# A change to a kernel

A Trainium2 kernel in Tile. Each change is traced through the code before it is run; then its result is given, and at the end why.

## The inputs

The reference program's inputs, by name, type and shape:

~~~text
L0_attn_src: float32 [4, 1024, 128]
L0_attn_ln1_g: float32 [128]
L0_attn_ln1_b: float32 [128]
L0_attn_ln2_g: float32 [128]
L0_attn_ln2_b: float32 [128]
L0_attn_W1: float32 [128, 512]
L0_attn_b1: float32 [512]
L0_attn_W2: float32 [512, 128]
L0_attn_b2: float32 [128]
L0_ffn_gate_w: float32 [8, 128]
L0_ffn_w1: float32 [8, 512, 128]
L0_ffn_b1: float32 [8, 512]
L0_ffn_w2: float32 [8, 128, 512]
L0_ffn_b2: float32 [8, 128]
L0_ffn_sw1: float32 [512, 128]
L0_ffn_sb1: float32 [512]
L0_ffn_sw2: float32 [128, 512]
L0_ffn_sb2: float32 [128]
L0_c: float32 [4, 128]
L0_wmod: float32 [128, 768]
~~~

## The kernel

This version passes the check below. Lines that stand in the diff are not repeated here, as marked.

~~~python
from contextlib import ExitStack
import concourse.bass as bass
import concourse.tile as tile
from concourse import mybir
from concourse._compat import with_exitstack
from concourse.masks import make_identity
F32 = mybir.dt.float32
BF16 = mybir.dt.bfloat16
AF = mybir.ActivationFunctionType
ALU = mybir.AluOpType
AX = mybir.AxisListType
P = 128
D = 128
B, S = 4, 1024
H, DH = 16, 8
W = 32
QT_N = 64
F = 512
NF = F // P
E = 8
BT = 4
TPB = S // P
NT = B * TPB
NBLK = NT // BT
EPS = 1e-5
MASKED = -1e9
@with_exitstack
def adaln_layer(
    ctx: ExitStack,
    tc: tile.TileContext,
    x,
    ln1_g,
    ln1_b,
    ln2_g,
    ln2_b,
    ffw1,
    ffb1,
    ffw2,
    ffb2,
    gate_t,
    w1_t,
    b1_t,
    w2_t,
    b2,
    c_t,
    wmod,
    out,
):
    nc = tc.nc
    cp = ctx.enter_context(tc.tile_pool(name="const", bufs=1))
    def const(name, shape, dtype=F32):
        return cp.tile(shape, dtype, tag=name, name=name)
    xr = const("xr", [P, NT, D])
    x_v = x.rearrange("b (t p) d -> b p t d", p=P)
    out_v = out.rearrange("b (t p) d -> b p t d", p=P)
    def load_x(b):
        nc.sync.dma_start(xr[:, b * TPB : (b + 1) * TPB, :], x_v[b])
    ct = const("ct", [P, B])
    nc.sync.dma_start(ct, c_t)
    wm = const("wm", [P, 6 * D])
    nc.sync.dma_start(wm, wmod)
    load_x(0)
    vecs = {}
    for name, src in (("g1", ln1_g), ("b1", ln1_b), ("g2", ln2_g), ("b2", ln2_b)):
        vecs[name] = const(f"ln_{name}", [P, D])
        nc.sync.dma_start(vecs[name], src.partition_broadcast(P))
    f1 = const("f1", [P, F])
    nc.sync.dma_start(f1, ffw1)
    f2 = const("f2", [P, NF, D])
    nc.sync.dma_start(f2, ffw2.rearrange("(c p) d -> p c d", p=P))
    fb1 = const("fb1", [P, NF])
    nc.sync.dma_start(fb1, ffb1)
    fb2 = const("fb2", [P, D])
    nc.sync.dma_start(fb2, ffb2.partition_broadcast(P))
    gate = const("gate", [P, E])
    nc.sync.dma_start(gate, gate_t)
    for b in range(1, B):
        load_x(b)
    b1e = const("b1e", [P, E + 1, NF])
    nc.sync.dma_start(b1e, b1_t)
    b2e = const("b2e", [E + 1, D])
    nc.sync.dma_start(b2e, b2)
    w1e = const("w1e", [P, E + 1, F])
    w2e = const("w2e", [P, E + 1, NF, D])
    for e in (E, *range(E)):
        nc.sync.dma_start(w1e[:, e, :], w1_t[e])
        nc.sync.dma_start(w2e[:, e, :, :], w2_t[e].rearrange("(c p) d -> p c d", p=P))
# ... lines 88 to 102 stand in the diff
        nc.gpsimd.memset(ml, 0.0)
        for qi, d in enumerate(starts):
            for sign in (1, -1):
                nc.gpsimd.affine_select(
                    out=ml[:, qi, :], in_=ml[:, qi, :], pattern=[[-sign, QT_N]],
# ... lines 108 to 146 stand in the diff
            nc.vector.bn_aggr(mv[:, t, :], st[:, t, :])
        nc.gpsimd.tensor_scalar(rs, mv[:, :, 1], EPS, None, ALU.add)
        nc.gpsimd.tensor_tensor(rs, rs, nhalf, ALU.pow)
        for t in range(BT):
# ... lines 151 to 465 stand in the diff
                nc.tensor.matmul(
                    py[:, t, :], lhsT=hg[:, c, cols], rhs=w2e[:, e, c, :],
                    start=c == 0, stop=c == NF - 1 and not shared,
                )
            if shared:
                nc.tensor.matmul(py[:, t, :], lhsT=wt[:, cols], rhs=b2e, start=False, stop=True)
        if shared:
            nc.vector.tensor_copy(acc, py)
            return
        for t in range(BT):
            nc.vector.scalar_tensor_tensor(
                acc[:, t, :], py[:, t, :], we[:, m * BT + t, e : e + 1], acc[:, t, :],
                ALU.mult, ALU.add,
            )
        if e == E - 1:
            b, half = divmod(m, TPB // BT)
            xs = xr[:, m * BT : (m + 1) * BT, :]
# ... lines 483 to 496 stand in the diff
    from concourse.bass_utils import run_bass_kernel_spmd
    a = {k: np.asarray(v) for k, v in inputs.items()}
    attn = lambda k: a["L0_attn_" + k]
    ffn = lambda k: a["L0_ffn_" + k]
    rows = lambda v: v.reshape(-1, NF, P).transpose(2, 0, 1)
    given = {
        "x": attn("src"),
        "ln1_g": attn("ln1_g"),
        "ln1_b": attn("ln1_b"),
        "ln2_g": attn("ln2_g"),
        "ln2_b": attn("ln2_b"),
        "ffw1": attn("W1"),
        "ffb1": attn("b1").reshape(NF, P).T,
        "ffw2": attn("W2"),
        "ffb2": attn("b2"),
        "gate_t": ffn("gate_w").T,
        "w1_t": np.concatenate([ffn("w1"), ffn("sw1")[None]]).transpose(0, 2, 1),
        "b1_t": rows(np.concatenate([ffn("b1"), ffn("sb1")[None]])),
        "w2_t": np.concatenate([ffn("w2"), ffn("sw2")[None]]).transpose(0, 2, 1),
        "b2": np.concatenate([ffn("b2"), ffn("sb2")[None]]),
        "c_t": a["L0_c"].T,
        "wmod": a["L0_wmod"],
    }
    nc = bacc.Bacc("TRN2", target_bir_lowering=False, num_devices=1)
    arrays, args = {}, []
    for name, v in given.items():
        v = np.ascontiguousarray(v)
        arrays[f"in_{name}"] = v
        args.append(
            nc.dram_tensor(f"in_{name}", v.shape, mybir.dt.from_np(v.dtype), kind="ExternalInput").ap()
        )
    args.append(nc.dram_tensor("out_0", (B, S, D), F32, kind="ExternalOutput").ap())
    with tile.TileContext(nc) as tc:
        adaln_layer(tc, *args)
    r = run_bass_kernel_spmd(nc, [arrays], core_ids=[0])
    return r.results[0]["out_0"]
~~~

## The check

Each version is built for the chip and then run in the instruction-level simulator with its race detector on. The run must end, and the outputs must be finite and agree with the reference within bounds. A version can fail by a data race, a semaphore race, a deadlock, NaN or inf, wrong values, a read of memory that it has not written, or a refusal by the build. The simulator fills memory that was never written with NaN and refuses most reads of bytes that still belong to an earlier tile. Tile gives a tile its slot at its first write; tiles of one tag take their slots in the order in which the code first writes them, while other ready work may be reordered; a deadlock over slots is found when the kernel is built. The race detector takes semaphore waits and drains, with what follows from them, as order. Queue order serves between TensorE's matmuls and transposes, except in the row-tile case below; on another engine it does not order a compute instruction's write after an earlier compute instruction's read, whatever the distance. It also counts as data races, when nothing orders them, two engines on one PSUM bank and 32-partition quadrant, reads included; two matmuls from different row tiles of one tiling mode into one bank and quadrant; and two Pool instructions in which different Q7 cores both read or both write the same 16 partitions, the cores being counted from each operand's start partition. A wait on an engine's compute instruction covers its earlier compute instructions. Most reads of SBUF or PSUM bytes last written under another tensor's name are refused, padding included.

## Change 1, to the kernel above

~~~diff
--- before.py
+++ after.py
@@ -88,15 +88,14 @@
     ident = const("ident", [P, P])
     make_identity(nc, ident)
     identb = const("identb", [P, P], BF16)
-    nc.vector.tensor_copy(identb, ident)
+    nc.scalar.copy(identb, ident)
     nhalf = const("nhalf", [P, BT])
     nc.gpsimd.memset(nhalf, -0.5)
-    tri = const("tri", [P, E, E])
-    nc.gpsimd.memset(tri, 1.0)
-    nc.gpsimd.affine_select(
-        out=tri, in_=tri, pattern=[[1, E], [-1, E]], compare_op=ALU.is_gt,
-        fill=0.0, base=0, channel_multiplier=0,
-    )
+    v9s = [const(f"v9{i}", [P, TPB, H, DH + 1]) for i in range(2)]
+    for v9 in v9s:
+        nc.gpsimd.memset(v9[:, :, :, DH : DH + 1], 1.0)
+    we = const("we", [P, NT, E + 1])
+    nc.gpsimd.memset(we[:, :, E : E + 1], 1.0)
     masks = []
     for v, starts in enumerate(((0, -W), (-W, -W), (-W, -2 * W))):
         ml = const(f"maskl{v}", [P, 2, QT_N], BF16)
@@ -108,39 +107,63 @@
                     compare_op=ALU.is_ge, fill=MASKED, base=W + sign * d, channel_multiplier=sign,
                 )
         masks.append(ml)
-    shifts = []
-    for v, d in enumerate((0, -W, -2 * W)):
-        sh = const(f"shift{v}", [QT_N + 3 * H, H, P], BF16)
-        nc.gpsimd.memset(sh, 1.0)
-        parts = sh[QT_N : QT_N + 3 * H, :, :]
-        nc.gpsimd.memset(parts, 0.0)
-        for part in range(3):
-            nc.gpsimd.affine_select(
-                out=parts, in_=parts, pattern=[[-1, H], [0, P]], compare_op=ALU.not_equal,
-                fill=1.0, base=-H * part, channel_multiplier=1,
-            )
-        rows = sh[0:QT_N, :, :]
-        nc.gpsimd.memset(rows, 0.0)
-        for sign in (1, -1):
-            nc.gpsimd.affine_select(
-                out=rows, in_=rows, pattern=[[0, H], [sign, P]], compare_op=ALU.is_ge,
-                fill=MASKED, base=W + sign * d, channel_multiplier=-sign,
-            )
-        shifts.append(sh)
     blk = const("blk", [P, 4])
     nc.vector.tensor_reduce(
         blk, ident.rearrange("p (g j d) -> p j g d", j=4, d=DH), AX.XY, ALU.max
     )
+    RQ = QT_N + 3 * H
+    seed = const("seed", [RQ, 3, P], BF16)
+    nc.gpsimd.memset(seed, 0.0)
+    for part in range(3):
+        nc.gpsimd.affine_select(
+            out=seed[QT_N:RQ, 0, 0:H], in_=seed[QT_N:RQ, 0, 0:H], pattern=[[-1, H]],
+            compare_op=ALU.not_equal, fill=1.0, base=-H * part, channel_multiplier=1,
+        )
+    shifts = []
+    for v, d in enumerate((0, -W, -2 * W)):
+        rows = seed[0:QT_N, v, :]
+        for sign in (1, -1):
+            nc.gpsimd.affine_select(
+                out=rows, in_=rows, pattern=[[sign, P]], compare_op=ALU.is_ge,
+                fill=MASKED, base=W + sign * d, channel_multiplier=-sign,
+            )
+        sh = const(f"shift{v}", [RQ, H, P], BF16)
+        nc.scalar.copy(sh[0:QT_N, :, :], rows.unsqueeze(1).to_broadcast([QT_N, H, P]))
+        nc.scalar.copy(
+            sh[QT_N:RQ, :, :], seed[QT_N:RQ, 0, 0:H].unsqueeze(2).to_broadcast([3 * H, H, P])
+        )
+        shifts.append(sh)
+    tri = const("tri", [P, E, E])
+    nc.gpsimd.memset(tri, 1.0)
+    nc.gpsimd.affine_select(
+        out=tri, in_=tri, pattern=[[1, E], [-1, E]], compare_op=ALU.is_gt,
+        fill=0.0, base=0, channel_multiplier=0,
+    )
+    npads = []
+    for i in range(2):
+        pad = const(f"npad{i}", [P, RQ], BF16)
+        for q in range(2):
+            rows = slice(q * QT_N, (q + 1) * QT_N)
+            nc.vector.tensor_copy(pad[rows, 0:QT_N], identb[rows, rows])
+        npads.append(pad)
     gball = const("gball", [P, B, D])
     h2t = const("h2t", [P, NT * P])
-    we = const("we", [P, NT, E + 1])
-    nc.gpsimd.memset(we, 1.0)
     def bcast(v, n=BT):
         return v.unsqueeze(1).to_broadcast([P, n, D])
-    def normalise(pool, dst, src, tag):
-        st = pool.tile([P, BT, 6], F32, tag="st", name=f"st_{tag}")
-        mv = pool.tile([P, BT, 2], F32, tag="mv", name=f"mv_{tag}")
-        rs = pool.tile([P, BT], F32, tag="rs", name=f"rs_{tag}")
+    one = ctx.enter_context(tc.tile_pool(name="one", bufs=1))
+    two = ctx.enter_context(tc.tile_pool(name="two", bufs=2))
+    small = ctx.enter_context(tc.tile_pool(name="small", bufs=3))
+    psb = ctx.enter_context(tc.tile_pool(name="psb", bufs=3, space=bass.MemoryType.PSUM))
+    pss = ctx.enter_context(tc.tile_pool(name="pss", bufs=1, space=bass.MemoryType.PSUM))
+    shared_bank = ctx.enter_context(tc.tile_pool(name="psq", bufs=1, space=bass.MemoryType.PSUM)).tile(
+        [P, 512], F32, tag="shared", name="shared_bank"
+    )
+    def bank(name, shape=None):
+        return pss.tile(shape or [P, 512], F32, tag="bank", name=name)
+    def normalise(dst, src, tag):
+        st = small.tile([P, BT, 6], F32, tag="st", name=f"st_{tag}")
+        mv = small.tile([P, BT, 2], F32, tag="mv", name=f"mv_{tag}")
+        rs = small.tile([P, BT], F32, tag="rs", name=f"rs_{tag}")
         for t in range(BT):
             nc.vector.bn_stats(st[:, t, :], src[:, t, :])
         for t in range(BT):
@@ -151,315 +174,300 @@
             nc.vector.tensor_scalar(
                 dst[:, t, :], src[:, t, :], mv[:, t, 0:1], rs[:, t : t + 1], ALU.subtract, ALU.mult
             )
-    with ExitStack() as ph:
-        one = ph.enter_context(tc.tile_pool(name="one", bufs=1))
-        two = ph.enter_context(tc.tile_pool(name="two", bufs=2))
-        small = ph.enter_context(tc.tile_pool(name="small", bufs=4))
-        psb = ph.enter_context(tc.tile_pool(name="psb", bufs=3, space=bass.MemoryType.PSUM))
-        pss = ph.enter_context(tc.tile_pool(name="pss", bufs=2, space=bass.MemoryType.PSUM))
-        def bank(name):
-            return pss.tile([P, 512], F32, tag="bank", name=name)
-        v9s, npads = [], []
-        for i in range(2):
-            v9 = one.tile([P, TPB, H, DH + 1], F32, tag=f"v9{i}", name=f"v9{i}")
-            nc.gpsimd.memset(v9, 1.0)
-            v9s.append(v9)
-            pad = one.tile([P, QT_N + 3 * H], BF16, tag=f"npad{i}", name=f"npad{i}")
-            for q in range(2):
-                rows = slice(q * QT_N, (q + 1) * QT_N)
-                nc.vector.tensor_copy(pad[rows, 0:QT_N], identb[rows, rows])
-            npads.append(pad)
-        sc = one.tile([P, B], F32, tag="sc", name="sc")
-        nc.scalar.activation(sc, ct, AF.Silu)
-        batches = {}
-        blocks = {}
-        kept = {}
-        def prep_batch(b):
-            cb = two.tile([P, P], F32, tag="cb", name=f"cb{b}", bufs=1)
-            nc.vector.tensor_copy(cb, sc[:, b : b + 1].to_broadcast([P, P]))
-            mod = two.tile([P, 6, D], F32, tag="mod", name=f"mod{b}")
-            for half in range(2):
-                pm = bank(f"pm{b}_{half}")
-                cols = slice(half * 3 * D, (half + 1) * 3 * D)
-                nc.tensor.matmul(pm[:, : 3 * D], lhsT=cb, rhs=wm[:, cols], start=True, stop=True)
-                nc.vector.tensor_copy(
-                    mod[:, 3 * half : 3 * half + 3, :].rearrange("p a d -> p (a d)"), pm[:, : 3 * D]
-                )
-            for a in (1, 4):
-                nc.vector.tensor_scalar(mod[:, a, :], mod[:, a, :], 1.0, None, ALU.add)
-            for a, dst in ((2, mod[:, 2, :]), (5, gball[:, b, :])):
-                g = mod[:, a, :]
-                pos = two.tile([P, D], F32, tag="pos", name=f"pos{b}_{a}", bufs=1)
-                neg = two.tile([P, D], F32, tag="neg", name=f"neg{b}_{a}", bufs=1)
+    sc = const("sc", [P, B])
+    nc.scalar.activation(sc, ct, AF.Silu)
+    batches = {}
+    heads = {}
+    def modulation(b):
+        cb = one.tile([P, P], F32, tag="pos", name=f"cb{b}")
+        nc.vector.tensor_copy(cb, sc[:, b : b + 1].to_broadcast([P, P]))
+        mod = two.tile([P, 2, 2, D], F32, tag="mod", name=f"mod{b}", bufs=3)
+        gates = one.tile([P, 2, D], F32, tag="gates", name=f"gates{b}")
+        ag = two.tile([P, 2, D], F32, tag="ag", name=f"ag{b}", bufs=3)
+        batches[b] = mod, ag
+        def product(half):
+            pm = bank(f"pm{b}_{half}")
+            cols = slice(half * 3 * D, (half + 1) * 3 * D)
+            nc.tensor.matmul(pm[:, : 3 * D], lhsT=cb, rhs=wm[:, cols], start=True, stop=True)
+            nc.vector.tensor_copy(mod[:, half, 0, :], pm[:, 0:D])
+            nc.vector.tensor_scalar(mod[:, half, 1, :], pm[:, D : 2 * D], 1.0, None, ALU.add)
+            nc.vector.tensor_copy(gates[:, half, :], pm[:, 2 * D : 3 * D])
+        def bound():
+            for a, dst in ((0, gates[:, 0, :]), (1, gball[:, b, :])):
+                g = gates[:, a, :]
+                pos = one.tile([P, D], F32, tag="pos", name=f"pos{b}_{a}")
+                neg = one.tile([P, D], F32, tag="neg", name=f"neg{b}_{a}")
                 nc.vector.tensor_scalar(pos, g, 0.0, None, ALU.is_ge)
                 nc.vector.tensor_scalar(neg, g, 0.0, None, ALU.is_lt)
                 nc.vector.scalar_tensor_tensor(pos, g, 0.25, pos, ALU.max, ALU.mult)
                 nc.vector.scalar_tensor_tensor(neg, g, -0.25, neg, ALU.min, ALU.mult)
                 nc.vector.tensor_tensor(dst, pos, neg, ALU.add)
-            ag = two.tile([P, 2, D], F32, tag="ag", name=f"ag{b}")
-            nc.vector.tensor_tensor(ag[:, 0, :], mod[:, 2, :], vecs["g2"], ALU.mult)
-            nc.vector.tensor_tensor(ag[:, 1, :], mod[:, 2, :], vecs["b2"], ALU.mult)
-            kt = two.tile([P, S], F32, tag="kt", name=f"kt{b}")
-            ks = two.tile([P, 4, S], F32, tag="ks", name=f"ks{b}")
-            win = two.tile([P, 2 * TPB - 2, H, DH + 1], F32, tag="win", name=f"win{b}")
-            batches[b] = (mod, ag, kt, ks, win)
-        def prep_block(b, half):
-            mod, _, kt, ks, win = batches[b]
-            v9 = v9s[b % 2]
-            t0 = half * BT
-            xs = xr[:, b * TPB + t0 : b * TPB + t0 + BT, :]
-            n4 = one.tile([P, BT, D], F32, tag="n4", name=f"n4_{b}_{half}")
-            normalise(small, n4, xs, f"a{b}_{half}")
-            nc.gpsimd.tensor_tensor(n4, n4, bcast(mod[:, 1, :]), ALU.mult)
-            nc.vector.tensor_tensor(n4, n4, bcast(mod[:, 0, :]), ALU.add)
-            nc.gpsimd.tensor_copy(
-                v9[:, t0 : t0 + BT, :, 0:DH], n4.rearrange("p t (h d) -> p t h d", d=DH)
-            )
-            pk = bank(f"pk{b}_{half}")
-            for t in range(BT):
-                nc.tensor.transpose(pk[:, t * P : (t + 1) * P], n4[:, t, :], ident)
-            cols = slice(t0 * P, (t0 + BT) * P)
-            nc.scalar.copy(kt[:, cols], pk)
-            for j in range(4):
+            nc.vector.tensor_tensor(ag[:, 0, :], gates[:, 0, :], vecs["g2"], ALU.mult)
+            nc.vector.tensor_tensor(ag[:, 1, :], gates[:, 0, :], vecs["b2"], ALU.mult)
+        return product, bound
+    def embed(b, half):
+        mod, _ = batches[b]
+        v9 = v9s[b % 2]
+        t0 = half * BT
+        n4 = one.tile([P, BT, D], F32, tag="n4", name=f"n4_{b}_{half}")
+        normalise(n4, xr[:, b * TPB + t0 : b * TPB + t0 + BT, :], f"a{b}_{half}")
+        nc.gpsimd.tensor_tensor(n4, n4, bcast(mod[:, 0, 1, :]), ALU.mult)
+        nc.vector.tensor_tensor(n4, n4, bcast(mod[:, 0, 0, :]), ALU.add)
+        nc.gpsimd.tensor_copy(
+            v9[:, t0 : t0 + BT, :, 0:DH], n4.rearrange("p t (h d) -> p t h d", d=DH)
+        )
+        return n4
+    def keys(b, half, n4):
+        if half == 0:
+            heads[b] = (
+                two.tile([P, S], F32, tag="kt", name=f"kt{b}"),
+                two.tile([P, 4, S], F32, tag="ks", name=f"ks{b}"),
+                two.tile([P, 2 * TPB - 2, H, DH + 1], F32, tag="win", name=f"win{b}"),
+            )
+        kt, ks, win = heads[b]
+        pk = bank(f"pk{b}_{half}")
+        for t in range(BT):
+            nc.tensor.transpose(pk[:, t * P : (t + 1) * P], n4[:, t, :], ident)
+        cols = slice(half * BT * P, (half + 1) * BT * P)
+        nc.scalar.copy(kt[:, cols], pk)
+        for j in range(4):
+            if j < 2:
                 nc.vector.tensor_scalar(
                     ks[:, j, cols], kt[:, cols], blk[:, j : j + 1], None, ALU.mult
                 )
-            if half:
-                wins = win.rearrange("p (t i) h d -> p i t (h d)", i=2)
-                vf = v9.rearrange("p t h d -> p t (h d)")
-                n = TPB - 1
-                nc.sync.dma_start(wins[0 : P - W, 0, :, :], vf[W:P, 0:n, :])
-                nc.sync.dma_start(wins[P - W : P, 0, :, :], vf[0:W, 1:TPB, :])
-                nc.sync.dma_start(wins[0:W, 1, :, :], vf[P - W : P, 0:n, :])
-                nc.sync.dma_start(wins[W:P, 1, :, :], vf[0 : P - W, 1:TPB, :])
-        def window(t, qi):
-            return min(max(t * P + qi * QT_N - W, 0), S - P)
-        def variant(t):
-            return 0 if t == 0 else 2 if t == TPB - 1 else 1
-        def scores(i):
-            b, t = divmod(i, TPB)
-            _, _, kt, ks, _ = batches[b]
-            npad = npads[t % 2]
-            nm = small.tile([P, H], F32, tag="nm", name=f"nm{i}")
-            for gp in range(2):
-                ps = psb.tile([P, 2, 4, P], F32, tag="big", name=f"s_{i}_{gp}")
-                for g2 in range(2):
+            else:
+                nc.scalar.activation(ks[:, j, cols], kt[:, cols], AF.Copy, scale=blk[:, j : j + 1])
+        if half:
+            wins = win.rearrange("p (t i) h d -> p i t (h d)", i=2)
+            vf = v9s[b % 2].rearrange("p t h d -> p t (h d)")
+            n = TPB - 1
+            nc.sync.dma_start(wins[0 : P - W, 0, :, :], vf[W:P, 0:n, :])
+            nc.sync.dma_start(wins[P - W : P, 0, :, :], vf[0:W, 1:TPB, :])
+            nc.sync.dma_start(wins[0:W, 1, :, :], vf[P - W : P, 0:n, :])
+            nc.sync.dma_start(wins[W:P, 1, :, :], vf[0 : P - W, 1:TPB, :])
+    def window(t, qi):
+        return min(max(t * P + qi * QT_N - W, 0), S - P)
+    def variant(t):
+        return 0 if t == 0 else 2 if t == TPB - 1 else 1
+    nms, nqs, exps, pos = {}, {}, {}, {}
+    def scores(i, gp):
+        b, t = divmod(i, TPB)
+        kt, ks, _ = heads[b]
+        if gp == 0:
+            nms[i] = small.tile([P, H], F32, tag="nm", name=f"nm{i}")
+        nm = nms[i]
+        ps = psb.tile([P, 2, 4, P], F32, tag="big", name=f"s_{i}_{gp}")
+        for g2 in range(2):
+            nc.tensor.matmul(
+                ps[:, g2, :, :],
+                lhsT=masks[variant(t)].rearrange("p a q -> p (a q)"),
+                rhs=identb.unsqueeze(1).to_broadcast([P, 4, P]),
+                start=True, stop=False, skip_group_check=True,
+            )
+        for qi in range(2):
+            for g2 in range(2):
+                rows = slice(32 * (2 * gp + g2), 32 * (2 * gp + g2 + 1))
+                q0, k0 = t * P + qi * QT_N, window(t, qi)
+                nc.tensor.matmul(
+                    ps[qi * QT_N : (qi + 1) * QT_N, g2, :, :],
+                    lhsT=kt[rows, q0 : q0 + QT_N], rhs=ks[rows, :, k0 : k0 + P],
+                    start=False, stop=True, skip_group_check=True,
+                )
+        nc.vector.tensor_reduce(
+            nm[:, 8 * gp : 8 * gp + 8].rearrange("p (g j) -> p g j", g=2),
+            ps, AX.X, ALU.max, negate=True,
+        )
+        if gp == 0:
+            return
+        parts = npads[i % 2][:, QT_N:RQ].rearrange("p (s h) -> p s h", s=3)
+        rest = small.tile([P, H], F32, tag="rest", name=f"rest{i}")
+        nc.gpsimd.tensor_copy(parts[:, 0, :], nm)
+        nc.gpsimd.tensor_tensor(rest, nm, parts[:, 0, :], ALU.subtract)
+        nc.gpsimd.tensor_copy(parts[:, 1, :], rest)
+        nc.gpsimd.tensor_tensor(parts[:, 2, :], rest, parts[:, 1, :], ALU.subtract)
+    def maxima(i):
+        pq = shared_bank[0:RQ, 320 + 64 * (i % 2) : 384 + 64 * (i % 2)].bitcast(BF16)
+        nc.tensor.transpose(pq, npads[i % 2], identb)
+        nqs[i] = two.tile([RQ, P], BF16, tag="nq", name=f"nq{i}")
+        nc.scalar.copy(nqs[i], pq)
+    def exponentials(i, gp):
+        b, t = divmod(i, TPB)
+        kt, ks, _ = heads[b]
+        nq = nqs[i]
+        ps = psb.tile([P, 2, 4, 2, QT_N], F32, tag="big", name=f"st_{i}_{gp}")
+        for g2 in range(2):
+            for j in range(4):
+                h = 4 * (2 * gp + g2) + j
+                if variant(t) == 1:
                     nc.tensor.matmul(
-                        ps[:, g2, :, :],
-                        lhsT=masks[variant(t)].rearrange("p a q -> p (a q)"),
-                        rhs=identb.unsqueeze(1).to_broadcast([P, 4, P]),
-                        start=True, stop=False, skip_group_check=True,
+                        ps[:, g2, j, :, :].rearrange("p a q -> p (a q)"),
+                        lhsT=shifts[1][:, h, :], rhs=nq,
+                        start=j == 0, stop=False, skip_group_check=True,
                     )
+                    continue
                 for qi in range(2):
-                    for g2 in range(2):
-                        rows = slice(32 * (2 * gp + g2), 32 * (2 * gp + g2 + 1))
-                        q0, k0 = t * P + qi * QT_N, window(t, qi)
-                        nc.tensor.matmul(
-                            ps[qi * QT_N : (qi + 1) * QT_N, g2, :, :],
-                            lhsT=kt[rows, q0 : q0 + QT_N], rhs=ks[rows, :, k0 : k0 + P],
-                            start=False, stop=True, skip_group_check=True,
-                        )
-                nc.vector.tensor_reduce(
-                    nm[:, 8 * gp : 8 * gp + 8].rearrange("p (g j) -> p g j", g=2),
-                    ps, AX.X, ALU.max, negate=True,
+                    which = (t * P + qi * QT_N - window(t, qi)) // W
+                    nc.tensor.matmul(
+                        ps[:, g2, j, qi, :],
+                        lhsT=shifts[which][:, h, :], rhs=nq[:, qi * QT_N : (qi + 1) * QT_N],
+                        start=j == 0 and qi == 0, stop=False, skip_group_check=True,
+                    )
+        for qi in range(2):
+            for g2 in range(2):
+                rows = slice(32 * (2 * gp + g2), 32 * (2 * gp + g2 + 1))
+                q0, k0 = t * P + qi * QT_N, window(t, qi)
+                nc.tensor.matmul(
+                    ps[:, g2, :, qi, :],
+                    lhsT=kt[rows, k0 : k0 + P], rhs=ks[rows, :, q0 : q0 + QT_N],
+                    start=False, stop=True, skip_group_check=True,
                 )
-            parts = npad[:, QT_N : QT_N + 3 * H].rearrange("p (s h) -> p s h", s=3)
-            rest = small.tile([P, H], F32, tag="rest", name=f"rest{i}")
-            nc.gpsimd.tensor_copy(parts[:, 0, :], nm)
-            nc.gpsimd.tensor_tensor(rest, nm, parts[:, 0, :], ALU.subtract)
-            nc.gpsimd.tensor_copy(parts[:, 1, :], rest)
-            nc.gpsimd.tensor_tensor(parts[:, 2, :], rest, parts[:, 1, :], ALU.subtract)
-            pq = pss.tile([QT_N + 3 * H, P], BF16, tag="bank", name=f"pq{i}")
-            nc.tensor.transpose(pq, npad, identb)
-            nq = two.tile([QT_N + 3 * H, P], BF16, tag="nq", name=f"nq{i}")
-            nc.scalar.copy(nq, pq)
-            return nq
-        def attend(i, nq):
-            b, t = divmod(i, TPB)
-            _, _, kt, ks, win = batches[b]
-            v9 = v9s[b % 2]
-            if i % BT == 0:
-                blocks[i // BT] = two.tile([P, BT, D], F32, tag="y", name=f"y{i // BT}")
-            y = blocks[i // BT][:, i % BT, :].rearrange("p (h d) -> p h d", d=DH)
-            exps = []
-            for gp in range(2):
-                ps = psb.tile([P, 2, 4, 2, QT_N], F32, tag="big", name=f"st_{i}_{gp}")
-                for g2 in range(2):
-                    for j in range(4):
-                        h = 4 * (2 * gp + g2) + j
-                        if variant(t) == 1:
-                            nc.tensor.matmul(
-                                ps[:, g2, j, :, :].rearrange("p a q -> p (a q)"),
-                                lhsT=shifts[1][:, h, :], rhs=nq,
-                                start=j == 0, stop=False, skip_group_check=True,
-                            )
-                            continue
-                        for qi in range(2):
-                            which = (t * P + qi * QT_N - window(t, qi)) // W
-                            nc.tensor.matmul(
-                                ps[:, g2, j, qi, :],
-                                lhsT=shifts[which][:, h, :], rhs=nq[:, qi * QT_N : (qi + 1) * QT_N],
-                                start=j == 0 and qi == 0, stop=False, skip_group_check=True,
-                            )
-                for qi in range(2):
-                    for g2 in range(2):
-                        rows = slice(32 * (2 * gp + g2), 32 * (2 * gp + g2 + 1))
-                        q0, k0 = t * P + qi * QT_N, window(t, qi)
-                        nc.tensor.matmul(
-                            ps[:, g2, :, qi, :],
-                            lhsT=kt[rows, k0 : k0 + P], rhs=ks[rows, :, q0 : q0 + QT_N],
-                            start=False, stop=True, skip_group_check=True,
-                        )
-                ex = two.tile([P, 2, 4, 2, QT_N], F32, tag="ex", name=f"ex_{i}_{gp}", bufs=3)
-                nc.scalar.activation(ex, ps, AF.Exp)
-                exps.append(ex)
-            po = bank(f"po{i}")
-            o = po[:, : H * (DH + 1)].rearrange("p (h d) -> p h d", d=DH + 1)
-            for gp in range(2):
-                for g2 in range(2):
-                    for j in range(4):
-                        h = 4 * (2 * gp + g2) + j
-                        for qi in range(2):
-                            w = 2 * t + qi
-                            edge = w == 0 or w == 2 * TPB - 1
-                            v = v9[:, t, h, :] if edge else win[:, w - 1, h, :]
-                            nc.tensor.matmul(
-                                o[qi * QT_N : (qi + 1) * QT_N, h, :],
-                                lhsT=exps[gp][:, g2, j, qi, :], rhs=v,
-                                start=True, stop=True, skip_group_check=True,
-                            )
-            rd = small.tile([P, H], F32, tag="rd", name=f"rd{i}")
-            nc.vector.reciprocal(rd, o[:, :, DH])
-            nc.vector.tensor_tensor(
-                y, o[:, :, 0:DH], rd.unsqueeze(2).to_broadcast([P, H, DH]), ALU.mult
-            )
-            nc.gpsimd.tensor_tensor(y, y, v9[:, t, :, 0:DH], ALU.add)
-        def transposed(dst, src, name):
-            pt = bank(name)
-            for t in range(BT):
-                nc.tensor.transpose(pt[:, t * P : (t + 1) * P], src[:, t, :], ident)
-            nc.scalar.copy(dst, pt)
-        def post(m, stage):
-            b = m * BT // TPB
-            mod, ag, _, _, _ = batches[b]
-            xs = xr[:, m * BT : (m + 1) * BT, :]
-            if stage == 0:
-                y = blocks.pop(m)
-                x1 = two.tile([P, BT, D], F32, tag="x1", name=f"x1_{m}")
-                normalise(small, x1, y, f"b{m}")
-                nc.gpsimd.tensor_tensor(x1, x1, bcast(vecs["g1"]), ALU.mult)
-                nc.vector.tensor_tensor(x1, x1, bcast(vecs["b1"]), ALU.add)
-                x1t = one.tile([P, BT * P], F32, tag="x1t", name=f"x1t_{m}")
-                transposed(x1t, x1, f"px1_{m}")
-                nc.gpsimd.tensor_tensor(x1, x1, bcast(fb2), ALU.add)
-                nc.gpsimd.tensor_tensor(xs, xs, bcast(ag[:, 1, :]), ALU.add)
-                kept[m] = x1, x1t
-            elif stage == 1:
-                x1, x1t = kept[m]
-                hf = one.tile([P, NF, BT * P], F32, tag="hf", name=f"hf_{m}")
-                for c in range(NF):
-                    pf = bank(f"pf{m}_{c}")
-                    nc.tensor.matmul(
-                        pf, lhsT=f1[:, c * P : (c + 1) * P], rhs=x1t, start=True, stop=True
-                    )
-                    nc.scalar.activation(hf[:, c, :], pf, AF.Relu, bias=fb1[:, c : c + 1])
-                kept[m] = x1, hf
-            elif stage == 2:
-                x1, hf = kept[m]
-                pf = bank(f"pg{m}")
-                for t in range(BT):
-                    cols = slice(t * P, (t + 1) * P)
-                    for c in range(NF):
-                        nc.tensor.matmul(
-                            pf[:, cols], lhsT=hf[:, c, cols], rhs=f2[:, c, :],
-                            start=c == 0, stop=c == NF - 1,
-                        )
-                nc.vector.tensor_tensor(x1, x1, pf.rearrange("p (t d) -> p t d", d=D), ALU.add)
-                normalise(small, x1, x1, f"c{m}")
-                nc.gpsimd.tensor_tensor(x1, x1, bcast(ag[:, 0, :]), ALU.mult)
-                nc.vector.tensor_tensor(xs, xs, x1, ALU.add)
-                kept[m] = x1, None
-            else:
-                x1, _ = kept.pop(m)
-                normalise(small, x1, xs, f"d{m}")
-                nc.gpsimd.tensor_tensor(x1, x1, bcast(mod[:, 4, :]), ALU.mult)
-                nc.vector.tensor_tensor(x1, x1, bcast(mod[:, 3, :]), ALU.add)
-                ht = h2t[:, m * BT * P : (m + 1) * BT * P]
-                transposed(ht, x1, f"ph{m}")
-                pl = bank(f"pl{m}")
-                lg = pl[:, : BT * E].rearrange("p (t e) -> p t e", e=E)
-                for t in range(BT):
-                    nc.tensor.matmul(
-                        lg[:, t, :], lhsT=ht[:, t * P : (t + 1) * P], rhs=gate, start=True, stop=True
-                    )
-                route(m, lg)
-        def route(m, lg):
-            mx = small.tile([P, BT], F32, tag="mx", name=f"mx{m}")
-            nc.vector.tensor_reduce(mx, lg, AX.X, ALU.max, negate=True)
-            pr = small.tile([P, BT, E], F32, tag="pr", name=f"pr{m}")
-            nc.vector.tensor_tensor(pr, lg, mx.unsqueeze(2).to_broadcast([P, BT, E]), ALU.add)
-            nc.scalar.activation(pr, pr, AF.Exp)
-            sm = small.tile([P, BT], F32, tag="sm", name=f"sm{m}")
-            nc.vector.tensor_reduce(sm, pr, AX.X, ALU.add)
-            nc.vector.reciprocal(sm, sm)
-            nc.vector.tensor_tensor(pr, pr, sm.unsqueeze(2).to_broadcast([P, BT, E]), ALU.mult)
-            four = [P, BT, E, E]
-            other, own = pr.unsqueeze(2).to_broadcast(four), pr.unsqueeze(3).to_broadcast(four)
-            gt = small.tile(four, F32, tag="gt", name=f"gt{m}", bufs=1)
-            eq = small.tile(four, F32, tag="eq", name=f"eq{m}", bufs=1)
-            nc.vector.tensor_tensor(gt, other, own, ALU.is_gt)
-            nc.vector.tensor_tensor(eq, other, own, ALU.is_equal)
-            nc.vector.tensor_tensor(eq, eq, tri.unsqueeze(1).to_broadcast(four), ALU.mult)
-            nc.vector.tensor_tensor(gt, gt, eq, ALU.add)
-            rk = small.tile([P, BT, E], F32, tag="rk", name=f"rk{m}")
-            nc.vector.tensor_reduce(rk, gt, AX.X, ALU.add)
-            nc.vector.scalar_tensor_tensor(
-                we[:, m * BT : (m + 1) * BT, 0:E], rk, 2.0, pr, ALU.is_lt, ALU.mult
-            )
-        prep_batch(0)
-        prep_block(0, 0)
-        prep_block(0, 1)
-        nq = None
-        for i in range(NT + BT + 1):
-            b, t = divmod(i, TPB)
-            after = scores(i) if i < NT else None
-            if 0 < i <= NT:
-                attend(i - 1, nq)
-            nq = after
-            if i > BT:
-                post((i - 1) // BT - 1, (i - 1) % BT)
-            if b + 1 < B:
-                if t == BT:
-                    prep_batch(b + 1)
-                if t in (BT, BT + 1):
-                    prep_block(b + 1, t - BT)
-    hp = ctx.enter_context(tc.tile_pool(name="hp", bufs=2))
-    ap = ctx.enter_context(tc.tile_pool(name="ap", bufs=2))
-    psh = ctx.enter_context(tc.tile_pool(name="psh", bufs=4, space=bass.MemoryType.PSUM))
-    psy = ctx.enter_context(tc.tile_pool(name="psy", bufs=3, space=bass.MemoryType.PSUM))
-    psw = ctx.enter_context(tc.tile_pool(name="psw", bufs=1, space=bass.MemoryType.PSUM))
+        ex = two.tile([P, 2, 4, 2, QT_N], F32, tag="ex", name=f"ex_{i}_{gp}", bufs=3)
+        nc.scalar.activation(ex, ps, AF.Exp)
+        exps[i, gp] = ex
+    blocks = {}
+    def values(i, quarter):
+        b, t = divmod(i, TPB)
+        _, _, win = heads[b]
+        v9 = v9s[b % 2]
+        if quarter == 0:
+            pos[i] = shared_bank[:, 160 * (i % 2) : 160 * (i % 2) + H * (DH + 1)].rearrange(
+                "p (h d) -> p h d", d=DH + 1
+            )
+        o = pos[i]
+        gp, g2 = divmod(quarter, 2)
+        for j in range(4):
+            h = 4 * quarter + j
+            for qi in range(2):
+                w = 2 * t + qi
+                edge = w == 0 or w == 2 * TPB - 1
+                v = v9[:, t, h, :] if edge else win[:, w - 1, h, :]
+                nc.tensor.matmul(
+                    o[qi * QT_N : (qi + 1) * QT_N, h, :],
+                    lhsT=exps[i, gp][:, g2, j, qi, :], rhs=v,
+                    start=True, stop=True, skip_group_check=True,
+                )
+        if quarter < 3:
+            return
+        if i % BT == 0:
+            blocks[i // BT] = two.tile([P, BT, D], F32, tag="y", name=f"y{i // BT}")
+        y = blocks[i // BT][:, i % BT, :].rearrange("p (h d) -> p h d", d=DH)
+        rd = small.tile([P, H], F32, tag="rd", name=f"rd{i}")
+        nc.vector.reciprocal(rd, o[:, :, DH])
+        nc.vector.tensor_tensor(y, o[:, :, 0:DH], rd.unsqueeze(2).to_broadcast([P, H, DH]), ALU.mult)
+        nc.gpsimd.tensor_tensor(y, y, v9[:, t, :, 0:DH], ALU.add)
+    kept = {}
+    def transposed(dst, src, name):
+        pt = bank(name)
+        for t in range(BT):
+            nc.tensor.transpose(pt[:, t * P : (t + 1) * P], src[:, t, :], ident)
+        nc.scalar.copy(dst, pt)
+    def residual(m):
+        return (xr[:, m * BT : (m + 1) * BT, :], *batches[m * BT // TPB])
+    def first_norm(m):
+        y = blocks.pop(m)
+        x1 = two.tile([P, BT, D], F32, tag="x1", name=f"x1_{m}")
+        normalise(x1, y, f"b{m}")
+        nc.gpsimd.tensor_tensor(x1, x1, bcast(vecs["g1"]), ALU.mult)
+        nc.vector.tensor_tensor(x1, x1, bcast(vecs["b1"]), ALU.add)
+        kept[m] = (x1,)
+    def turn(m):
+        (x1,) = kept[m]
+        xs, _, ag = residual(m)
+        x1t = one.tile([P, BT * P], F32, tag="x1t", name=f"x1t_{m}")
+        transposed(x1t, x1, f"px1_{m}")
+        nc.gpsimd.tensor_tensor(x1, x1, bcast(fb2), ALU.add)
+        nc.gpsimd.tensor_tensor(xs, xs, bcast(ag[:, 1, :]), ALU.add)
+        hf = one.tile([P, NF, BT * P], F32, tag="hf", name=f"hf_{m}")
+        kept[m] = x1, x1t, hf
+    def widen(m, c, parts=(0, 1)):
+        x1, x1t, hf = kept[m]
+        if parts[0] == 0:
+            kept[m, c] = bank(f"pf{m}_{c}")
+        pf = kept[m, c]
+        for part in parts:
+            cols = slice(part * 2 * P, (part + 1) * 2 * P)
+            nc.tensor.matmul(
+                pf[:, cols], lhsT=f1[:, c * P : (c + 1) * P], rhs=x1t[:, cols], start=True, stop=True
+            )
+        if parts[-1] == 1:
+            nc.scalar.activation(hf[:, c, :], pf, AF.Relu, bias=fb1[:, c : c + 1])
+    def narrow(m, t):
+        x1, _, hf = kept[m]
+        pg = bank(f"pg{m}_{t}", [P, D])
+        for c in range(NF):
+            nc.tensor.matmul(
+                pg, lhsT=hf[:, c, t * P : (t + 1) * P], rhs=f2[:, c, :],
+                start=c == 0, stop=c == NF - 1,
+            )
+        nc.vector.tensor_tensor(x1[:, t, :], x1[:, t, :], pg, ALU.add)
+    def later_norms(m):
+        x1, _, _ = kept.pop(m)
+        xs, mod, ag = residual(m)
+        normalise(x1, x1, f"c{m}")
+        nc.gpsimd.tensor_tensor(x1, x1, bcast(ag[:, 0, :]), ALU.mult)
+        nc.vector.tensor_tensor(xs, xs, x1, ALU.add)
+        normalise(x1, xs, f"d{m}")
+        nc.gpsimd.tensor_tensor(x1, x1, bcast(mod[:, 1, 1, :]), ALU.mult)
+        nc.vector.tensor_tensor(x1, x1, bcast(mod[:, 1, 0, :]), ALU.add)
+        kept[m] = x1
+    def turn_again(m):
+        transposed(h2t[:, m * BT * P : (m + 1) * BT * P], kept.pop(m), f"ph{m}")
+    def route(m):
+        lg = shared_bank[:, 448 : 448 + BT * E].rearrange("p (t e) -> p t e", e=E)
+        for t in range(BT):
+            cols = slice((m * BT + t) * P, (m * BT + t + 1) * P)
+            nc.tensor.matmul(lg[:, t, :], lhsT=h2t[:, cols], rhs=gate, start=True, stop=True)
+        mx = small.tile([P, BT], F32, tag="mx", name=f"mx{m}")
+        nc.vector.tensor_reduce(mx, lg, AX.X, ALU.max, negate=True)
+        pr = small.tile([P, BT, E], F32, tag="pr", name=f"pr{m}")
+        nc.vector.tensor_tensor(pr, lg, mx.unsqueeze(2).to_broadcast([P, BT, E]), ALU.add)
+        nc.scalar.activation(pr, pr, AF.Exp)
+        sm = small.tile([P, BT], F32, tag="sm", name=f"sm{m}")
+        nc.vector.tensor_reduce(sm, pr, AX.X, ALU.add)
+        nc.vector.reciprocal(sm, sm)
+        nc.vector.tensor_tensor(pr, pr, sm.unsqueeze(2).to_broadcast([P, BT, E]), ALU.mult)
+        four = [P, BT, E, E]
+        other, own = pr.unsqueeze(2).to_broadcast(four), pr.unsqueeze(3).to_broadcast(four)
+        gt = small.tile(four, BF16, tag="gt", name=f"gt{m}", bufs=1)
+        eq = small.tile(four, BF16, tag="eq", name=f"eq{m}", bufs=1)
+        nc.vector.tensor_tensor(gt, other, own, ALU.is_gt)
+        nc.vector.tensor_tensor(eq, other, own, ALU.is_equal)
+        nc.vector.tensor_tensor(eq, eq, tri.unsqueeze(1).to_broadcast(four), ALU.mult)
+        nc.vector.tensor_tensor(gt, gt, eq, ALU.add)
+        rk = small.tile([P, BT, E], F32, tag="rk", name=f"rk{m}")
+        nc.vector.tensor_reduce(rk, gt, AX.X, ALU.add)
+        nc.vector.scalar_tensor_tensor(
+            we[:, m * BT : (m + 1) * BT, 0:E], rk, 2.0, pr, ALU.is_lt, ALU.mult
+        )
+    accs = {}
+    pair = []
     def up(m, e):
-        hg = hp.tile([P, NF, BT * P], F32, tag="hg", name=f"hg{m}_{e}", bufs=3)
+        if len(pair) % 2 == 0:
+            pair.append(two.tile([P, 2, NF, BT * P], F32, tag="ks", name=f"hg{m}_{e}"))
+            hg = pair[-1][:, 0, :, :]
+        else:
+            hg = pair.pop()[:, 1, :, :]
+        ph = None
         for c in range(NF):
-            ph = psh.tile([P, BT * P], F32, tag="ph", name=f"ph{m}_{e}_{c}")
+            if c % 2 == 0:
+                ph = psb.tile([P, 2, BT * P], F32, tag="big", name=f"ph{m}_{e}_{c}")
             nc.tensor.matmul(
-                ph, lhsT=w1e[:, e, c * P : (c + 1) * P], rhs=h2t[:, m * BT * P : (m + 1) * BT * P],
-                start=True, stop=True,
-            )
-            nc.scalar.activation(hg[:, c, :], ph, AF.Gelu, bias=b1e[:, e, c : c + 1])
+                ph[:, c % 2, :], lhsT=w1e[:, e, c * P : (c + 1) * P],
+                rhs=h2t[:, m * BT * P : (m + 1) * BT * P], start=True, stop=True,
+            )
+            nc.scalar.activation(hg[:, c, :], ph[:, c % 2, :], AF.Gelu, bias=b1e[:, e, c : c + 1])
         return hg
-    accs = {}
     def down(m, e, hg):
         shared = e == E
         if shared:
-            pw = psw.tile([E + 1, BT * P], F32, tag="pw", name=f"pw{m}")
+            pw = bank(f"pw{m}", [E + 1, BT * P])
             for t in range(BT):
                 nc.tensor.transpose(pw[:, t * P : (t + 1) * P], we[:, m * BT + t, :], ident)
-            wt = ap.tile([E + 1, BT * P], F32, tag="wt", name=f"wt{m}")
+            wt = two.tile([E + 1, BT * P], F32, tag="kt", name=f"wt{m}")
             nc.vector.tensor_copy(wt, pw)
-            accs[m] = ap.tile([P, BT, D], F32, tag="acc", name=f"acc{m}")
+            accs[m] = two.tile([P, BT, D], F32, tag="y", name=f"acc{m}")
         acc = accs[m]
-        py = psy.tile([P, BT, D], F32, tag="py", name=f"py{m}_{e}")
+        py = bank(f"py{m}_{e}", [P, BT, D])
         for t in range(BT):
             cols = slice(t * P, (t + 1) * P)
             for c in range(NF):
@@ -483,14 +491,100 @@
             nc.vector.tensor_tensor(acc, acc, bcast(gball[:, b, :]), ALU.mult)
             nc.gpsimd.tensor_tensor(xs, xs, acc, ALU.add)
             nc.sync.dma_start(out_v[b][:, half * BT : (half + 1) * BT, :], xs)
-    before = None
+    def experts():
+        before = None
+        for m in range(NBLK):
+            for e in (E, *range(E)):
+                hg = up(m, e)
+                yield
+                if before is not None:
+                    down(*before)
+                    yield
+                before = m, e, hg
+        down(*before)
+    places = {}
+    def at(i, place, f, *args):
+        places.setdefault((i, place), []).append(lambda: f(*args))
+    embedded = {}
+    def embed_at(b, half):
+        embedded[half] = embed(b, half)
+    def keys_at(b, half):
+        keys(b, half, embedded.pop(half))
+    mods = {}
+    def modulation_at(b):
+        mods[b] = modulation(b)
+        mods[b][0](0)
+    for b in range(1, B):
+        i = (b - 1) * TPB
+        at(i + 1, "b", modulation_at, b)
+        at(i + 1, "d", lambda b=b: (mods[b][0](1), mods[b][1]()))
     for m in range(NBLK):
-        for e in (E, *range(E)):
-            hg = up(m, e)
-            if before is not None:
-                down(*before)
-            before = m, e, hg
-    down(*before)
+        q = m * BT
+        at(q + 6, "e", first_norm, m)
+        at(q + 8, "a", turn, m)
+        at(q + 8, "c", widen, m, 0)
+        at(q + 8, "d", widen, m, 1, (0,))
+        at(q + 9, "a", widen, m, 1, (1,))
+        at(q + 9, "b", widen, m, 2, (0,))
+        at(q + 9, "c", widen, m, 2, (1,))
+        at(q + 9, "d", widen, m, 3, (0,))
+        at(q + 10, "a", widen, m, 3, (1,))
+        at(q + 10, "b", narrow, m, 0)
+        at(q + 10, "d", narrow, m, 1)
+        at(q + 11, "a", narrow, m, 2)
+        at(q + 11, "c", narrow, m, 3)
+        at(q + 11, "e", later_norms, m)
+        at(q + 14, "c", turn_again, m)
+        at(q + 15, "d", route, m)
+    for b in range(1, B):
+        i = (b - 1) * TPB
+        at(i + 3, "b", embed_at, b, 0)
+        at(i + 5, "c", keys_at, b, 0)
+        at(i + 5, "d", embed_at, b, 1)
+        at(i + 6, "d", keys_at, b, 1)
+    with tc.manual_schedule(engines={mybir.EngineType.PE}):
+        product, bound = modulation(0)
+        first = embed(0, 0)
+        product(0)
+        keys(0, 0, first)
+        product(1)
+        second = embed(0, 1)
+        keys(0, 1, second)
+        bound()
+        work = experts()
+        last = max(i for i, _ in places)
+        for i in range(last + 1):
+            def go(place):
+                for f in places.get((i, place), ()):
+                    f()
+                if i > NT + 2:
+                    next(work)
+            if i < NT:
+                scores(i, 0)
+            go("a")
+            if 0 <= i - 3 < NT:
+                values(i - 3, 0)
+            if 0 <= i - 2 < NT:
+                exponentials(i - 2, 0)
+            go("b")
+            if 0 <= i - 1 < NT:
+                maxima(i - 1)
+            if 0 <= i - 3 < NT:
+                values(i - 3, 1)
+            if i < NT:
+                scores(i, 1)
+            go("c")
+            if 0 <= i - 3 < NT:
+                values(i - 3, 2)
+            if 0 <= i - 2 < NT:
+                exponentials(i - 2, 1)
+            go("d")
+            if 0 <= i - 3 < NT:
+                values(i - 3, 3)
+            for f in places.get((i, "e"), ()):
+                f()
+        for _ in work:
+            pass
 def kernel(**inputs):
     import concourse.bacc as bacc
     import numpy as np
~~~

### Trace

1. The hunks, in order.
 - Constants: `identb` moves to `nc.scalar.copy`. `v9s`, `we` and `npads` become constants, with only their ones columns memset. `seed` [112, 3, 128] feeds `shifts` through ScalarE copies, and `tri` moves.
 - Pools: one set for the whole kernel. PSUM is `psb` 3 x 2 banks, `pss` tag `bank` 1 bank and `shared_bank` 1 bank.
 - `prep_batch` becomes `modulation` with closures `product` and `bound`. `prep_block` becomes `embed` and `keys`.
 - `scores` and `attend` split into `scores`, `maxima`, `exponentials` and `values`, with `o`, `pq` and `lg` in `shared_bank`.
 - `post` splits into `first_norm` to `route`. `gt` and `eq` become BF16.
 - `up` and `down` reuse tags `ks`, `big`, `kt`, `y` and `bank`.
 - The driver has a `places` table and runs under `manual_schedule` for PE.

2. Constants. Does every byte of `seed` exist before `nc.scalar.copy` reads it? `nc.gpsimd.memset(seed, 0.0)` covers all 112 partitions. The selects put 1 at p = h + 16*part for the last 48 partitions and the mask at 0..63, as the removed 3-D patterns did. The broadcasts are [64, 16, 128] and [48, 16, 128], matching their outputs. `npads` columns 0..63 come from `identb`, and columns 64..111 from `parts` before `maxima`. These places close.

3. `v9` has only column 8 memset. Columns 0..7 come from `embed`, both halves of which precede the window DMAs in `keys(b, 1)`. For b = 2, `embed` runs at i = 11 and 13, while `values(7, 3)`, the last reader of batch 0, runs at i = 10. `we` column 8 is memset and columns 0..7 come from `route(m)` before the transpose in `down(m, E)`. Closed.

4. Shared PSUM bank. `o` takes words 0..143 or 160..303. `pq` takes 320..383 or 384..447, which is 128 BF16 each. `lg` takes 448..479, so there is no overlap. Every matmul there is `start=True, stop=True`, so no open sum loses its bits. ScalarE reads `pq` while VectorE may read `o`. It is one tensor, and Tile serialises two engines on one bank of a tensor. All contractions there have K = 128, hence no differing row tiles.

5. Single slot of `bank`: can another tile be first written while `pf` is half filled? At i = 9, place b runs `modulation_at(2)` first, then `widen(0, 2, (0,))`; place c finishes it; place d runs `product(1)` before `widen(0, 3, (0,))`. At i = 13, place c runs `widen(1, 2, (1,))` before `keys_at(2, 0)`, by order of registration. From i = 35, `next(work)` calls 1 and 2 are `up`, 3 is `down`, 4 is `up`, and so on, so `down` falls on places a and c and `up` on b and d. The openings at i = 36 d, 37 b and 37 d meet only `up`, which uses `big`. No cycle arises there.

6. Other tags. `ex` has three slots. `ex[i-3, 0]` ends at `values(i-3, 1)`, before `exponentials(i-2, 1)` takes the fourth tile. `x1` has two: `turn_again(m)` at q+14 c precedes `first_norm(m+2)` at q+14 e. `mod` has three: `mod3` comes at i = 17, after `later_norms(1)` at i = 15. `cb` shares `pos`, and both products precede `bound`. For `hg`, the third pair comes after both downs of the first.

7. SBUF bytes per partition. Constants: `xr` and `h2t` 32768, `w1e` and `w2e` 36864, `shifts` 12288, `v9s` 9216, and the rest 16704, making 107840. Pool `one`: 512+1024+512+2048+2048+8192 = 14336. Pool `two`: 6144+3072+8192+32768+16128+512+12288+4096+4096 = 87296. Pool `small`: 3 x 624 + 1024 = 2896. The total is 212368 against 208 KiB = 212992. Rounding small tiles to 32 bytes adds about 240. This fits with a few hundred bytes left, although the Trainium skill's SBUF page gives the usable size only as about 208 KiB.

8. Now who writes `mod` before the first read? `modulation(b)` itself writes only `cb`: `mod = two.tile(...)` is a declaration. The writes sit in the closure `product`: `nc.vector.tensor_copy(mod[:, half, 0, :], pm[:, 0:D])` and the `tensor_scalar` into `mod[:, half, 1, :]`. For b = 1, `modulation_at` calls `mods[b][0](0)` at i = 1, and `embed_at(1, 0)` follows at i = 3, so that batch is in order. The same holds for b = 2 and 3.

9. For b = 0 the driver reads:
 `product, bound = modulation(0)`
 `first = embed(0, 0)`
 `product(0)`
 Inside `embed(0, 0)` stand `nc.gpsimd.tensor_tensor(n4, n4, bcast(mod[:, 0, 1, :]), ALU.mult)` and `nc.vector.tensor_tensor(n4, n4, bcast(mod[:, 0, 0, :]), ALU.add)`. Both read `mod0` in the code before any instruction has written it. Could scheduling move the write forward? Dependencies come from access history in program order, so the later `product(0)` is a write after those reads and must follow them. `manual_schedule` names only PE and does not turn a read that precedes its write into a dependent of it.

10. Does another line fill `mod0` earlier? Its tag `mod` has no earlier tile, no memset covers it, and the removed `prep_batch(0)` wrote all of `mod` before `prep_block(0, 0)`. That ordering is gone. At the moment of the read the tile has had no first write, hence no slot and no data. If the read were let through, the bytes would be NaN or some other content, spreading through `n4` to `v9`, `kt` and the output.

11. Forecast. The fault in step 9 is certain on every schedule and sits at the head of the run. The tight space and the shared bank are lesser doubts that closed. The first failure should be the read of unwritten `mod0`. A rejection of the same read while building, or NaN, are less likely names for it.

Verdict before the run: it reads memory that it has not written, or goes out of bounds (chance of passing: 4 in 100).

### Result

The version read memory that it had not written, or went out of bounds.

~~~text
RuntimeError: Attempt to read data for sbuf tensor mod0_242 (id: 43) accessed memory that's uninitialized
~~~

## Trying a fix

Step 9 found this fault: `mod0_242` in the message is the `mod0` that `embed(0, 0)` reads before `product(0)` first writes it. A repair must place that write ahead of the reads; batches 1 to 3 and both gate reads in `bound` are already ordered.

~~~diff
--- before.py
+++ after.py
@@ -545,6 +545,6 @@
     with tc.manual_schedule(engines={mybir.EngineType.PE}):
         product, bound = modulation(0)
+        product(0)
         first = embed(0, 0)
-        product(0)
         keys(0, 0, first)
         product(1)
~~~

`product(0)` now writes both rows of `mod[:, 0]` that `embed(0, 0)` reads, so those reads depend on the writes. `embed` issues no PE instruction, so the manual PE order, the turns of `bank` and the space total stay the same. `product(1)` still precedes `bound`. The remaining risk is a race or wrong value that the early stop hid, for instance in the shared PSUM bank or the reused tags; their counts close, so passing is likely. Chance of passing: 86 in 100.

The patched version passed the check.

The run confirms that with `product(0)` first the check finds no other failure; the patched version was not run on a chip. The patch cures the fault. It keeps change 1 whole, and gives up only the chance that the normalisation in `embed(0, 0)` comes ahead of the writes of `product(0)` in the code. `modulation_at` already calls product 0 before `embed_at` for batches 1 to 3.

## Why change 1 failed

By the check's own rule, bytes must be written before they are read, and Tile takes its dependencies in the order in which the code issues the accesses. Before change 1, `prep_batch(0)` filled `mod` ahead of `prep_block(0, 0)`. A chip would be harmed too (not run): stale SBUF bytes would scale and shift `n4`, which feeds `v9`, `kt` and the output.

The trace in hindsight. The forecast was right. Steps 8 and 9 decided it.

Step 1 says that `v9s`, `we` and `npads` become constants with only their ones columns memset. `we` was a constant already, and `npads` has no ones column and no memset. Neither slip touches the fault.

Step 10 says "hence no slot"; the build finished and the simulator found the tensor in SBUF, so the tile had a place and lacked only data.

Step 5 says "`up` on b and d"; its own count makes call 1, at i = 35 place a, an `up` as well. No conflict follows.

The byte sums of step 7 recount to 107840, 14336, 87296 and 2896, in all 212368. The failing run got through the build, so the space fits. The patched version's pass settles for the simulator the doubts over the shared bank, the single `bank` slot and the reused tags.

To carry over. When a change splits a helper into a declaration and closures that do the writes, check at every call site, the start-up calls included, that the call which writes the bytes comes before the first read of those bytes; a call that writes other bytes of the tile, as `product(1)` does, may come later.
